# A change to a kernel

A Trainium2 kernel in raw Bass. Each change is traced through the code before it is run; then its result is given, and at the end why.

## The inputs

The reference program's inputs, by name, type and shape:

~~~text
x: float32 [64, 64, 256]
ctx_2048: float32 [64, 64, 256]
itok_BxS_0_1023: int32 [64, 64]
mask_BxS2_bk0: bool [64, 64]
L0_ffn_gate_w: float32 [32, 256]
L0_ffn_gate_bias: float32 [32]
L0_ffn_w1: float32 [32, 256, 128]
L0_ffn_w2: float32 [32, 128, 256]
L0_ffn_w3: float32 [32, 256, 128]
L0_ffn_shared_gate: float32 [256, 256]
L0_ffn_shared_up: float32 [256, 256]
L0_ffn_shared_down: float32 [256, 256]
L1_xattn_Wh: float32 [2, 128, 128]
L1_xattn_wg_w: float32 [256, 256]
L1_xattn_wo_w: float32 [256, 256]
L1_xattn_gn_gamma: float32 [256]
L1_xattn_gn_beta: float32 [256]
L1_ffn_in_gamma: float32 [256]
L1_ffn_in_beta: float32 [256]
L1_ffn_agg_w: float32 [256, 256]
L1_ffn_agg_b: float32 [256]
L1_ffn_pn_gamma: float32 [256]
L1_ffn_pn_beta: float32 [256]
L1_ffn_d1_w: float32 [256, 1024]
L1_ffn_d1_b: float32 [1024]
L1_ffn_d2_w: float32 [1024, 256]
L1_ffn_d2_b: float32 [256]
L1_ffn_bc_w: float32 [256, 256]
L1_ffn_bc_b: float32 [256]
L1_ffn_gate_w: float32 [256, 256]
L1_ffn_gate_b: float32 [256]
L1_ffn_out_gamma: float32 [256]
L1_ffn_out_beta: float32 [256]
L2_xattn_W_kvc: float32 [256, 64]
L2_xattn_W_dq: float32 [256, 96]
L2_xattn_W_uq: float32 [96, 2048]
L2_xattn_W_qr: float32 [96, 1024]
L2_xattn_W_uk: float32 [64, 2048]
L2_xattn_W_kr: float32 [64, 64]
L2_xattn_W_uv: float32 [64, 2048]
L2_xattn_W_o: float32 [2048, 256]
L2_ffn_w1: float32 [704, 256]
L2_ffn_w2: float32 [704, 256]
L2_ffn_w3: float32 [256, 704]
L3_xattn_gamma: float32 []
L3_ffn_gate_w: float32 [8, 256]
L3_ffn_w1: float32 [8, 256, 176]
L3_ffn_w2: float32 [8, 176, 256]
L3_ffn_w3: float32 [8, 256, 176]
L3_ffn_sw1: float32 [256, 176]
L3_ffn_sw2: float32 [176, 256]
L3_ffn_sw3: float32 [256, 176]
~~~

## The kernel

This version passes the check below. Parts that the changes do not touch are left out, as marked.

~~~python
from contextlib import ExitStack
import numpy as np
import concourse.bass as bass
from concourse import mybir
ALU = mybir.AluOpType
ACT = mybir.ActivationFunctionType
AX = mybir.AxisListType
F32 = mybir.dt.float32
BF16 = mybir.dt.bfloat16
I32 = mybir.dt.int32
U32 = mybir.dt.uint32
U8 = mybir.dt.uint8
P = 128
B, S, D = 64, 64, 256
N = B * S
NT = N // P
DK = D // P
LN_EPS = 1e-5
NEG = -1e30
# ... lines 20 to 25 stand in the diff
HID2, EPS2 = 704, 1e-8
H3 = 8
DQ3 = S // H3
E3, HID3, TOP3, SCALE3 = 8, 176, 2, 2.5
HH3 = HID3 // 2
T3 = N * TOP3 // P + E3 - 1
ROW3 = D + 1
LANES = 2
CREDIT = LANES
WIDE = 4
def ready(t, lanes=LANES):
    return t + 1 + lanes
def freed(t):
    return t + 1
def loaded(i):
    return 16 * i + 16
# ... lines 42 to 45 left out
def settle(eng, passed):
    eng.sem_inc(passed, 1)
class Chain:
    def __init__(self, eng, sem, start=0):
        self.eng, self.sem, self.start, self.n = eng, sem, start, 0
    def link(self, ins):
        self.n += 1
        ins.then_inc(self.sem, 1)
        self.eng.wait_ge(self.sem, self.start + self.n)
# ... lines 55 to 63 left out
    def put(name, v, rows=slice(0, P)):
# ... lines 65 to 89 left out
def open_sems(nc, ctx, names):
    OPENED.append(names)
    got = {n: nc.alloc_semaphore(f"{n}_{len(OPENED)}") for n in names.split()}
    HELD.extend(got.values())
    return got
# ... lines 95 to 98 left out
def give_credit(pool, sems, names, step=1):
    for n in names.split():
        pool.sem_inc(sems[n], CREDIT * step)
# ... lines 102 to 105 left out
def at_tile(ap, t):
    return ap[:, bass.ds(t, 1), :].rearrange("p a n -> p (a n)")
RSQRT_SEED = 0x5F3759DF
def finish_stats(nc, c, tag, eps=LN_EPS, src=None, mean=None, rstd=None):
    src, mean, rstd = src or c.bn, mean or c.mean, rstd or c.rstd
    with ExitStack() as ctx:
        s = open_sems(nc, ctx, f"{tag}_chain {tag}_half_set")
        block = ctx.enter_context(nc.Block())
# ... lines 114 to 135 left out
        def _(pool):
            nc.gpsimd.memset(c.minus_half[:, :], -0.5).then_inc(s[f"{tag}_half_set"], 1)
# ... lines 138 to 140 left out
def transpose_tile(nc, c, bank, src):
    for k in range(DK):
        last = nc.tensor.transpose(bank[:, k * P:(k + 1) * P], src[:, k * P:(k + 1) * P], c.ident)
    return last
# ... lines 145 to 150 left out
def stage_first(nc, c):
    with ExitStack() as ctx:
        CH = 4
        s = open_sems(nc, ctx, "consts_loaded " + " ".join(f"x_loaded{n}" for n in range(CH)))
        block = ctx.enter_context(nc.Block())
        xt = c.d["x"].rearrange("(n p) d -> p n d", p=P)
        @block.sync
        def _(sp):
            for n in range(CH):
                sp.dma_start(c.x[:, 8 * n:8 * n + 8, :], xt[:, 8 * n:8 * n + 8, :]).then_inc(s[f"x_loaded{n}"], 16)
            sp.dma_start(c.const[:, :], c.d["const"]).then_inc(s["consts_loaded"], 16)
            sp.wait_ge(s["consts_loaded"], 16)
        @block.vector
        def _(dve):
            for n in range(CH):
                dve.wait_ge(s[f"x_loaded{n}"], 16)
                for t in range(8 * n, 8 * n + 8):
                    nc.vector.bn_stats(c.bn[:, t, :], c.x[:, t, :])
def stage_l0_attention(nc, c):
    with ExitStack() as ctx:
        sb = lambda n, sh, dt=F32: ctx.enter_context(nc.sbuf_tensor(n, sh, dt))
# ... lines 172 to 185 left out
        block = ctx.enter_context(nc.Block())
        ctx_d = c.d["ctx"]
        ITER_LINKS = 6 * WIDE
        def feat(j): return c.bank[2 * j]
# ... lines 190 to 193 left out
        def _(sp):
# ... lines 195 to 199 left out
            for b in range(2):
                src = c.d["mask"].rearrange("(t b) k -> b t k", b=2)[b:b + 1].broadcast_to([64, NT, S // 4])
# ... lines 202 to 257 left out
                    transpose_tile(nc, c, feat(j)[:, D:2 * D], ctx_in[:, j, :]).then_inc(s["feat_ready"], 1)
# ... lines 259 to 294 left out
        def _(act):
# ... lines 296 to 300 left out
            with act.Fori(0, NT // WIDE) as i:
                for j in range(WIDE):
# ... lines 303 to 305 left out
                    act.copy(fT[:, j, :, :].rearrange("p k n -> p (k n)"), feat(j)[:, :]).then_inc(s["feat_copied"], 1)
                for j in range(WIDE):
# ... lines 308 to 312 left out
                    act.copy(kraw[64:P, j, :], keys(j)[64:P, 0:P]).then_inc(s["key_copied"], 1)
# ... lines 314 to 329 left out
                for j in range(WIDE):
# ... lines 331 to 333 left out
                    act.copy(probT[:, j, :], att(j)[:, 0:P]).then_inc(s["probT_copied"], 1)
# ... lines 335 to 375 left out
def add_and_stats(nc, c, ch, t, psum, scale, done):
    ch.link(nc.vector.scalar_tensor_tensor(out=at_tile(c.x, t), in0=psum, scalar=scale, in1=at_tile(c.x, t),
                                           op0=ALU.mult, op1=ALU.add))
    ch.link(nc.vector.bn_stats(at_tile(c.bn, t), at_tile(c.x, t)))
    ch.eng.sem_inc(done, 1)
def token_loop(i, lanes=LANES):
    return [(j, i * lanes + j) for j in range(lanes)]
def stage_l0_shared(nc, c):
    with ExitStack() as ctx:
        sb = lambda n, sh, dt=F32: ctx.enter_context(nc.sbuf_tensor(n, sh, dt))
        wgu = sb("wgu", [P, DK, 2 * FS0]); wd = sb("wd", [P, FS0 // P, D]); wg = sb("wgate", [P, DK, E0])
        xn = sb("xn_b", [P, WIDE, D]); xT = sb("xT_b", [P, WIDE, DK, P])
        sig = sb("sig_b", [P, WIDE, D]); hT = sb("hT_b", [P, WIDE, D]); zero = sb("zero_b", [P, 1024])
        s = open_sems(nc, ctx, "b_weights zero_set zeroed xn_ready feat_ready feat_copied hid_ready sig_ready "
                      "hT_ready logit_ready logit_copied down_ready x_done b_chain "
                      + " ".join(f"xn_stored{j}" for j in range(WIDE)))
        block = ctx.enter_context(nc.Block())
        def hid(j): return c.bank[2 * j]
        def feat(j): return c.bank[2 * j + 1][:, 0:D]
        def logit(j): return c.bank[2 * j + 1][:, 0:E0]
        def down(j): return c.bank[2 * j + 1][:, D:2 * D]
        @block.sync
        def _(sp):
            for dst, src in ((wg[:, :, :], c.d["g0w"]), (wgu[:, :, 0:FS0], c.d["s0g"]),
# ... lines 400 to 415 stand in the diff
        def _(pool):
            nc.gpsimd.memset(zero[:, :], 0.0).then_inc(s["zero_set"], 1)
            give_credit(pool, s, "xn_ready feat_ready feat_copied hid_ready sig_ready hT_ready logit_ready "
                        "logit_copied down_ready x_done", WIDE // CREDIT)
            for j in range(WIDE):
                pool.sem_inc(s[f"xn_stored{j}"], 16)
        @block.tensor
        def _(pe):
            pe.wait_ge(s["b_weights"], 64)
            with pe.Fori(0, NT // WIDE) as i:
                for j, t in token_loop(i, WIDE):
                    pe.wait_ge(s["xn_ready"], ready(t, WIDE))
                    pe.wait_ge(s["x_done"], freed(t))
                    transpose_tile(nc, c, feat(j), xn[:, j, :]).then_inc(s["feat_ready"], 1)
                for j, t in token_loop(i, WIDE):
                    pe.wait_ge(s["feat_copied"], ready(t, WIDE))
                    pe.wait_ge(s["hT_ready"], freed(t))
# ... lines 433 to 436 left out
                    last.then_inc(s["hid_ready"], 1)
# ... lines 438 to 441 left out
                for j, t in token_loop(i, WIDE):
                    pe.wait_ge(s["hT_ready"], ready(t, WIDE))
# ... lines 444 to 447 left out
                    last.then_inc(s["down_ready"], 1)
        @block.scalar
        def _(act):
            with act.Fori(0, NT // WIDE) as i:
                for j, t in token_loop(i, WIDE):
                    act.wait_ge(s["feat_ready"], ready(t, WIDE))
                    act.wait_ge(s["logit_ready"], freed(t))
                    act.copy(xT[:, j, :, :].rearrange("p k n -> p (k n)"), feat(j)[:, 0:D]).then_inc(s["feat_copied"], 1)
                for j, t in token_loop(i, WIDE):
                    act.wait_ge(s["hid_ready"], ready(t, WIDE))
                    act.wait_ge(s["hT_ready"], freed(t))
                    nc.scalar.activation(sig[:, j, :], hid(j)[:, 0:D], ACT.Sigmoid).then_inc(s["sig_ready"], 1)
                    act.wait_ge(s["logit_ready"], ready(t, WIDE))
                    nc.scalar.activation(at_tile(c.score0, t), logit(j)[:, 0:E0],
                                         ACT.Sigmoid).then_inc(s["logit_copied"], 1)
        @block.vector
        def _(dve):
            with dve.Fori(0, NT // WIDE) as i:
# ... lines 466 to 470 left out
                for j, t in token_loop(i, WIDE):
                    dve.wait_ge(s["sig_ready"], ready(t, WIDE))
                    dve.wait_ge(s["down_ready"], freed(t))
                    ch.link(nc.vector.tensor_tensor(sig[:, j, :], hid(j)[:, 0:D], sig[:, j, :], ALU.mult))
                    nc.vector.tensor_tensor(hT[:, j, :], hid(j)[:, D:2 * D], sig[:, j, :],
                                            ALU.mult).then_inc(s["hT_ready"], 1)
                for j, t in token_loop(i, WIDE):
                    dve.wait_ge(s["down_ready"], ready(t, WIDE))
# ... lines 479 to 481 left out
def stage_l0_route(nc, c):
    with ExitStack() as ctx:
        sb = lambda n, sh, dt=F32: ctx.enter_context(nc.sbuf_tensor(n, sh, dt))
# ... lines 485 to 491 left out
        s = open_sems(nc, ctx, "r_bias r_chain r_chosen r_counts r_iota")
        block = ctx.enter_context(nc.Block())
        @block.sync
        def _(sp):
            sp.dma_start(bias[:, :], c.d["g0b"].broadcast_to([P, E0])).then_inc(s["r_bias"], 16)
# ... lines 497 to 597 left out
def stage_l0_slots(nc, c):
    with ExitStack() as ctx:
        sb = lambda n, sh, dt=F32: ctx.enter_context(nc.sbuf_tensor(n, sh, dt))
# ... lines 601 to 603 left out
        s = open_sems(nc, ctx, "s_zero s_iota hot_ready cols_ready hot_used s_done s_chain")
        block = ctx.enter_context(nc.Block())
        acc = c.bank[0][0:CAP0, 0:E0 * 6]
        @block.gpsimd
        def _(pool):
            give_credit(pool, s, "hot_ready cols_ready hot_used")
            nc.gpsimd.memset(zeros[:, :], 0.0).then_inc(s["s_zero"], 1)
        @block.scalar
        def _(act):
            with act.Fori(0, NT // LANES) as i:
                for j, t in token_loop(i):
                    act.wait_ge(s["hot_used"], freed(t))
                    act.copy(cols[:, j, :], c.slot_cols[:, bass.ds(t, 1), :, :].rearrange(
                        "p a e n -> p (a e n)")).then_inc(s["cols_ready"], 1)
# ... lines 618 to 643 left out
        def _(pe):
            pe.wait_ge(s["s_zero"], 1)
            nc.tensor.matmul(acc, zeros[:, 0:CAP0], zeros[:, :], start=True, stop=False, skip_group_check=True)
            with pe.Fori(0, NT // LANES) as i:
                for j, t in token_loop(i):
                    pe.wait_ge(s["hot_ready"], ready(t))
                    pe.wait_ge(s["cols_ready"], ready(t))
                    for e in range(E0):
                        last = nc.tensor.matmul(acc[:, 6 * e:6 * e + 6], hot[:, j, e, :], cols[:, j, 6 * e:6 * e + 6],
                                                start=False, stop=False, skip_group_check=True)
                    last.then_inc(s["hot_used"], 1)
            nc.tensor.matmul(acc, zeros[:, 0:CAP0], zeros[:, :], start=False, stop=True,
                             skip_group_check=True).then_inc(s["s_done"], 1)
# ... lines 657 to 817 stand in the diff
        wg = sb("wg_c", [P, DK, D]); xn = sb("xn_c", [P, WIDE, D]); xT = sb("xT_c", [P, WIDE, DK, P])
        zeros = sb("zeros_c", [P, P]); padded = sb("padded", [S, H1, 3 * S])
        s = open_sems(nc, ctx, "c_weights c_zero xn_ready feat_ready feat_copied gate_ready gate_copied used_ready "
                      "sum_done c_chain padded_ready mixT_ready")
        block = ctx.enter_context(nc.Block())
        total = c.bank[7][0:S, 0:H1 * S]
        def feat(j): return c.bank[j][:, 0:D]
        def gate(j): return c.bank[j][:, D:2 * D]
        @block.sync
        def _(sp):
            sp.dma_start(wg[:, :, :], c.d["wg"].rearrange("(k p) n -> p k n", p=P)).then_inc(s["c_weights"], 16)
        @block.gpsimd
        def _(pool):
            give_credit(pool, s, "xn_ready feat_ready feat_copied gate_ready gate_copied used_ready", WIDE // CREDIT)
            nc.gpsimd.memset(zeros[:, :], 0.0).then_inc(s["c_zero"], 1)
            nc.gpsimd.memset(padded[:, :, :], 0.0).then_inc(s["c_zero"], 1)
        @block.tensor
        def _(pe):
# ... lines 836 to 838 left out
            with pe.Fori(0, NT // WIDE) as i:
                for j, t in token_loop(i, WIDE):
                    pe.wait_ge(s["xn_ready"], ready(t, WIDE))
                    pe.wait_ge(s["gate_copied"], freed(t))
                    transpose_tile(nc, c, feat(j), xn[:, j, :]).then_inc(s["feat_ready"], 1)
                for j, t in token_loop(i, WIDE):
                    pe.wait_ge(s["feat_copied"], ready(t, WIDE))
# ... lines 846 to 855 left out
            nc.tensor.matmul(total, zeros[:, 0:S], zeros[:, :], start=False, stop=True,
                             skip_group_check=True).then_inc(s["sum_done"], 1)
# ... lines 858 to 865 left out
        def _(act):
            with act.Fori(0, NT // WIDE) as i:
                for j, t in token_loop(i, WIDE):
                    act.wait_ge(s["feat_ready"], ready(t, WIDE))
                    act.wait_ge(s["used_ready"], freed(t))
                    act.copy(xT[:, j, :, :].rearrange("p k n -> p (k n)"), feat(j)[:, 0:D]).then_inc(s["feat_copied"], 1)
                for j, t in token_loop(i, WIDE):
                    act.wait_ge(s["gate_ready"], ready(t, WIDE))
                    nc.scalar.activation(at_tile(c.gate1, t), gate(j)[:, 0:D], ACT.Relu).then_inc(s["gate_copied"], 1)
# ... lines 875 to 889 left out
def stage_l1_mix(nc, c):
    with ExitStack() as ctx:
        sb = lambda n, sh, dt=F32: ctx.enter_context(nc.sbuf_tensor(n, sh, dt))
        wo = sb("wo_m", [P, DK, D]); gamma = sb("gn_gamma", [P, D]); beta = sb("gn_beta", [P, D])
        bn = sb("bn_m", [P, WIDE, 6]); mv = sb("mv_m", [P, WIDE, 2]); ve = sb("ve_m", [P, WIDE]); rs = sb("rs_m", [P, WIDE])
        y = sb("y_m", [P, WIDE, D]); yT = sb("yT_m", [P, WIDE, D])
        s = open_sems(nc, ctx, "m_weights mixed_ready var_ready rstd_ready y_ready yT_ready yT_copied out_ready "
                      "x_done mix_chain dve_passed")
        block = ctx.enter_context(nc.Block())
        LINKS = 6
        def mixed(j): return c.bank[2 * j]
        def turned(j): return c.bank[2 * j + 1][:, 0:D]
        def out(j): return c.bank[2 * j + 1][:, D:2 * D]
        @block.sync
        def _(sp):
            sp.dma_start(wo[:, :, :], c.d["wo"].rearrange("(k p) n -> p k n", p=P)).then_inc(s["m_weights"], 16)
            sp.dma_start(gamma[:, :], c.d["gng"].broadcast_to([P, D])).then_inc(s["m_weights"], 16)
            sp.dma_start(beta[:, :], c.d["gnb"].broadcast_to([P, D])).then_inc(s["m_weights"], 16)
# ... lines 908 to 936 left out
        def _(act):
            with act.Fori(0, NT // WIDE) as i:
                for j, t in token_loop(i, WIDE):
                    act.wait_ge(s["yT_ready"], ready(t, WIDE))
                    act.wait_ge(s["out_ready"], freed(t))
                    act.copy(yT[:, j, :], turned(j)[:, 0:D]).then_inc(s["yT_copied"], 1)
# ... lines 943 to 969 left out
                    nc.vector.tensor_tensor(y[:, j, :], y[:, j, :], at_tile(c.gate1, t), ALU.mult).then_inc(s["y_ready"], 1)
# ... lines 971 to 979 left out
def stage_l1_think(nc, c):
    with ExitStack() as ctx:
        sb = lambda n, sh, dt=F32: ctx.enter_context(nc.sbuf_tensor(n, sh, dt))
        M = B
# ... lines 984 to 988 left out
        bn = sb("bn_t", [M, 6]); mv = sb("mv_t", [M, 2]); ve = sb("ve_t", [M, 1]); rs = sb("rs_t", [M, 1])
# ... lines 990 to 993 left out
        block = ctx.enter_context(nc.Block())
# ... lines 995 to 1092 left out
def stage_l1_broadcast(nc, c):
    with ExitStack() as ctx:
        sb = lambda n, sh, dt=F32: ctx.enter_context(nc.sbuf_tensor(n, sh, dt))
# ... lines 1096 to 1098 left out
        bn = sb("bn_g", [P, WIDE, 6]); mv = sb("mv_g", [P, WIDE, 2]); ve = sb("ve_g", [P, WIDE]); rs = sb("rs_g", [P, WIDE])
# ... lines 1100 to 1102 left out
        block = ctx.enter_context(nc.Block())
        LINKS = 8
        def feat(j): return c.bank[2 * j]
# ... lines 1106 to 1134 left out
                    transpose_tile(nc, c, feat(j), xn[:, j, :]).then_inc(s["feat_ready"], 1)
# ... lines 1136 to 1204 left out
        sb = lambda n, sh, dt=F32: ctx.enter_context(nc.sbuf_tensor(n, sh, dt))
# ... lines 1206 to 1226 left out
            def _(sp):
                for dst, src in ((wdq[:, :, :], c.d["wdq"].rearrange("(k p) n -> p k n", p=P)), (wuqT[:, :, :], c.d["wuqT"]),
                                 (wukT[:, :, :], c.d["wukT"]), (wuvT[:, :, :], c.d["wuvT"]), (wqr[:, :, :], c.d["wqr"]),
                                 (wo[:, :, :], c.d["wo2"]), (seg_i[:, :], c.d["seg"])):
                    sp.dma_start(dst, src).then_inc(s["l_weights"], 16)
                sp.wait_ge(s["l_weights"], 112)
# ... lines 1233 to 1255 left out
            def _(dve):
                ch = Chain(dve, s["seg_chain"])
                dve.wait_ge(s["l_weights"], 112)
                ch.link(nc.vector.tensor_copy(seg[:, :], seg_i[:, :]))
                nc.vector.tensor_scalar(seg_lo[:, :], seg[:, :], float(LOOKBACK), None, ALU.subtract)
        block = ctx.enter_context(nc.Block())
        def run(eng, ahead, behind, after=lambda t, j: None):
# ... lines 1263 to 1315 left out
                transpose_tile(nc, c, bank(j, 0), xn[:, j, :]).then_inc(s["feat_ready"], 1)
# ... lines 1317 to 1474 left out
def stage_l2_ternary(nc, c):
    with ExitStack() as ctx:
        sb = lambda n, sh, dt=F32: ctx.enter_context(nc.sbuf_tensor(n, sh, dt))
# ... lines 1478 to 1485 left out
        with ExitStack() as pre:
# ... lines 1487 to 1499 left out
            def _(pool):
                nc.gpsimd.memset(raw12[:, :, :, HID2:HW], 0.0).then_inc(s["q_zero"], 1)
                nc.gpsimd.memset(raw3[:, FT2 - 1, :], 0.0).then_inc(s["q_zero"], 1)
                nc.gpsimd.memset(ones[:, :], 1.0).then_inc(s["q_zero"], 1)
            @block.tensor
            def _(pe):
                pe.wait_ge(s["q_zero"], 3)
                pe.wait_ge(s["q_sums"], 3)
                nc.tensor.matmul(c.bank[0][:, 0:3], ones[:, :], ab[:, :], start=True, stop=True).then_inc(s["q_total"], 1)
            @block.vector
            def _(dve):
# ... lines 1511 to 1521 left out
                for n in range(3):
                    src = raw12[:, :, n, :] if n < 2 else raw3[:, :, :]
# ... lines 1524 to 1529 left out
        block = ctx.enter_context(nc.Block())
        def feat(j): return c.bank[4 * j]
# ... lines 1532 to 1536 left out
        def turned(j, f):
            bank = c.bank[4 * j + (1 if f < 4 else 3)]
            return bank[0:min(P, HID2 - f * P), (f % 4) * P:(f % 4 + 1) * P]
        def out(j):
            return c.bank[4 * j + 2][:, 0:D]
# ... lines 1542 to 1571 left out
        def _(pe):
            def features(t, j):
                pe.wait_ge(s["xn_ready"], ready(t))
                pe.wait_ge(s["feat_copied"], freed(t))
                transpose_tile(nc, c, feat(j), xn[:, j, :]).then_inc(s["feat_ready"], 1)
# ... lines 1577 to 1586 left out
            def turn(t, j):
                pe.wait_ge(s["h_ready"], ready(t))
                for f in range(FT2):
                    last = nc.tensor.transpose(turned(j, f), sig[:, j, f * P:min(HID2, f * P + P)], c.ident)
                last.then_inc(s["turned_ready"], 1)
# ... lines 1592 to 1617 left out
        def _(act):
# ... lines 1619 to 1622 left out
            def sigmoid(t, j):
                act.wait_ge(s["up_ready"], ready(t))
                act.wait_ge(s["turned_ready"], freed(t))
                for n, hidden, src in up_chunks(j)[0:2]:
                    last = nc.scalar.activation(sig[:, j, hidden], src, ACT.Sigmoid)
                last.then_inc(s["sig_ready"], 1)
# ... lines 1629 to 1648 left out
        def _(dve):
# ... lines 1650 to 1658 left out
            def hidden(t, j):
                dve.wait_ge(s["sig_ready"], ready(t))
                for n, cols, src in up_chunks(j)[2:4]:
                    last = v.tensor_tensor(sig[:, j, cols], src, sig[:, j, cols], ALU.mult)
                last.then_inc(s["h_ready"], 1)
# ... lines 1664 to 1667 left out
            def add(t, j):
                dve.wait_ge(s["down_ready"], ready(t))
                add_and_stats(nc, c, Chain(dve, s["add_chain"], 2 * t), t, out(j), 1.0, s["x_done"])
# ... lines 1671 to 1690 left out
def stage_l3_attention(nc, c):
    with ExitStack() as ctx:
        sb = lambda n, sh, dt=F32: ctx.enter_context(nc.sbuf_tensor(n, sh, dt))
        R = 9 * DQ3
        BUF, LEAD, QU = 4, 2, 4
# ... lines 1696 to 1699 left out
        rows = sb("rows_3", [8 * H3, BUF, P], BF16)
# ... lines 1701 to 1714 left out
        block = ctx.enter_context(nc.Block())
# ... lines 1716 to 1727 left out
        def wait(eng, sem, count):
            if not (isinstance(count, int) and count <= 0):
                eng.wait_ge(s[sem], count)
# ... lines 1731 to 1805 left out
        def _(pool):
# ... lines 1807 to 1811 left out
            def values(a):
# ... lines 1813 to 1847 left out
            def finish(a):
# ... lines 1849 to 1885 left out
        def _(pe):
# ... lines 1887 to 1916 left out
            def read(a, i):
# ... lines 1918 to 1929 left out
                for lt in ((None,) if i in SUMMED else range(DK)):
                    for r in range(4):
                        src = es[:, slot(i, r), :] if lt is None else e[:, slot(i, r), lt, :]
# ... lines 1933 to 2057 left out
def stage_l3_gate(nc, c):
    with ExitStack() as ctx:
        sb = lambda n, sh, dt=F32: ctx.enter_context(nc.sbuf_tensor(n, sh, dt))
# ... lines 2061 to 2063 left out
        block = ctx.enter_context(nc.Block())
        XNS, FEATS = WIDE, 4
        feat = lambda t: c.bank[t % FEATS][:, 0:D]
        logitsT = lambda i: c.bank[FEATS + i % 2][0:E3, :]
        scores = c.bank[FEATS + 2][:, 0:WIDE * E3]
        def wait(eng, sem, count):
            if count > 0:
                eng.wait_ge(s[sem], count)
        @block.sync
        def _(sp):
            sp.dma_start(wg[:, :, :], c.d["g3w"].rearrange("(k p) n -> p k n", p=P)).then_inc(s["g3_loaded"], 16)
            for k in range(DK):
                rows = slice(k * P, (k + 1) * P)
# ... lines 2077 to 2081 left out
            for n in range(2):
                rows = slice(n * HH3, (n + 1) * HH3)
# ... lines 2084 to 2088 left out
        def _(pe):
            def features(t):
                pe.wait_ge(s["xn_ready"], t + 1)
                wait(pe, "feat_copied", t + 1 - FEATS)
                transpose_tile(nc, c, feat(t), xn[:, t % XNS, :]).then_inc(s["feat_ready"], 1)
# ... lines 2094 to 2100 left out
            def turn(i):
# ... lines 2102 to 2118 left out
        def _(act):
            def copy(t):
                act.wait_ge(s["feat_ready"], t + 1)
                act.copy(c.xT3[:, t, :], feat(t)).then_inc(s["feat_copied"], 1)
            def sigmoid(i):
                act.wait_ge(s["logit_ready"], i + 1)
                wait(act, "score_turned", i - 1)
                nc.scalar.activation(scoreT[:, i % 2, :], logitsT(i), ACT.Sigmoid).then_inc(s["score_ready"], 1)
# ... lines 2127 to 2148 left out
        sb = lambda n, sh, dt=F32: ctx.enter_context(nc.sbuf_tensor(n, sh, dt))
# ... lines 2150 to 2158 left out
        block = ctx.enter_context(nc.Block())
# ... lines 2160 to 2162 left out
        def _(pool):
            nc.gpsimd.iota(number[:, :], pattern=[[1, T3]], base=0, channel_multiplier=0,
                           allow_small_or_imprecise_dtypes=True).then_inc(s["r3_iota"], 1)
            for k in range(TOP3):
                nc.gpsimd.iota(c.home3[:, :, k], pattern=[[P, NT]], base=k * N,
                               channel_multiplier=1).then_inc(s["r3_iota"], 1)
        @block.tensor
        def _(pe):
            pe.wait_ge(s["r3_chosen"], 1)
            nc.tensor.matmul(c.bank[0][:, 0:NT * E3], before_b[:, :], mask_b[:, :, :].rearrange("p t e -> p (t e)"),
                             start=True, stop=True)
            nc.tensor.matmul(c.bank[1][:, 0:NT * E3], ones_b[:, :], mask_b[:, :, :].rearrange("p t e -> p (t e)"),
                             start=True, stop=True).then_inc(s["r3_counted"], 1)
# ... lines 2176 to 2236 left out
def stage_l3_experts(nc, c):
    with ExitStack() as ctx:
        sb = lambda n, sh, dt=F32: ctx.enter_context(nc.sbuf_tensor(n, sh, dt))
# ... lines 2240 to 2243 left out
        sig = sb("sig_3", [P, 2, HID3]); hid = sb("hid_3", [P, 2, HID3]); hT = sb("hT_3", [HH3, 2, 2 * P])
        y = sb("y_3", [P, GOT, D]); parts = sb("parts_y3", [P, SUMS, TOP3, D])
        ring = lambda name, n: [f"{name}{j}" for j in range(n)]
# ... lines 2247 to 2251 left out
        block = ctx.enter_context(nc.Block())
        gates = lambda u: c.bank[u % 2]
        turned = lambda u: c.bank[2 + u % 2][0:HH3, 0:2 * P]
        feat = lambda n: c.bank[4 + n % 2][:, 0:D]
        out = lambda u: c.bank[6 + u % 2][:, 0:D]
        ot = c.d["out"].rearrange("(n p) d -> p n d", p=P)
        def wait(eng, sem, count):
            if count > 0:
                eng.wait_ge(s[sem], count)
# ... lines 2261 to 2303 left out
        def _(pe):
# ... lines 2305 to 2308 left out
            def hidden(u):
                wait(pe, "hid_ready", u - 1)
                if not routed(u):
                    src, w = lambda k: c.xT3[:, tile(u), k * P:(k + 1) * P], lambda k: c.w13_3[:, k, E3, :]
                else:
                    n = u - FIRST
                    pe.wait_ge(s["xT_ready"], n + 1)
                    src = lambda k: xT[:, n % 3, k * P:(k + 1) * P]
# ... lines 2317 to 2320 left out
            def turn(u):
# ... lines 2322 to 2326 left out
            def features(n):
                pe.wait_ge(s[got_in[n % GOT]], 16 * (n // GOT) + 16)
                wait(pe, "xT_ready", n - 1)
                transpose_tile(nc, c, feat(n), got[:, n % GOT, 0:D]).then_inc(s["feat_ready"], 1)
            def down(u):
# ... lines 2332 to 2350 left out
        def _(act):
            def sigmoid(u):
                act.wait_ge(s["hidden_ready"], u + 1)
                wait(act, "hid_ready", u - 1)
                nc.scalar.activation(sig[:, u % 2, :], gates(u)[:, 0:HID3], ACT.Sigmoid).then_inc(s["sig_ready"], 1)
            def copy(u):
                act.wait_ge(s["turned_ready"], u + 1)
                wait(act, "down_ready", u - 1)
                act.copy(hT[:, u % 2, :], turned(u)).then_inc(s["hT_ready"], 1)
            def features(n):
                act.wait_ge(s["feat_ready"], n + 1)
                wait(act, "hidden_ready", FIRST + n - 2)
                act.copy(xT[:, n % 3, :], feat(n)).then_inc(s["xT_ready"], 1)
# ... lines 2364 to 2378 left out
        def _(dve):
# ... lines 2380 to 2385 left out
            def product(u):
# ... lines 2387 to 2392 left out
            def finish(u):
# ... lines 2394 to 2396 left out
                else:
                    n = u - FIRST
                    wait(dve, y_out[n % GOT], 16 * (n // GOT))
# ... lines 2400 to 2477 left out
def build_program(nc, d):
# ... lines 2479 to 2482 left out
    with ExitStack() as ctx:
        sb = lambda n, sh, dt=F32: ctx.enter_context(nc.sbuf_tensor(n, sh, dt))
        c.bank = [ctx.enter_context(nc.psum_tensor(f"bank{k}", [P, 512], F32)) for k in range(8)]
        c.x = sb("x_all", [P, NT, D])
        c.bn = sb("bn_all", [P, NT, 6])
        c.mean = sb("mean_all", [P, NT])
        c.rstd = sb("rstd_all", [P, NT])
        c.small = sb("small", [P, 5, NT])
        c.minus_half = sb("minus_half", [P, NT])
# ... lines 2492 to 2498 stand in the diff
        c.xn_rows = nc.dram_tensor("xn_rows", (NX, D), F32, kind="Internal").ap()
        c.q_parts = nc.dram_tensor("q_parts", (3, DQ3, B * H3, D), BF16, kind="Internal").ap()
        c.k_parts = nc.dram_tensor("k_parts", (DQ3, 3, B * H3, D), BF16, kind="Internal").ap()
        c.decay, c.lower = part("decay"), part("lower")
        c.cos_one = part("one")
        stage_first(nc, c)
        layers(nc, c)
def lay_out(inputs):
    f = {k: np.asarray(v) for k, v in inputs.items()}
    a = {
        "x": f["x"].reshape(N, D),
        "ctx": f["ctx_2048"].reshape(N, D),
        "ctx_cols": f["ctx_2048"].reshape(NT, P, DK, P).transpose(0, 3, 2, 1),
        "mask": f["mask_BxS2_bk0"].view(np.int32),
        "seg": f["itok_BxS_0_1023"].reshape(NT, P).T,
        "const": constants(),
        "wh": f["L1_xattn_Wh"],
        "whT": f["L1_xattn_Wh"].transpose(0, 2, 1),
        "wkvc": f["L2_xattn_W_kvc"],
        "wkvcT": f["L2_xattn_W_kvc"].T,
# ... lines 2519 to 2525 stand in the diff
    }
    for n in ("in_gamma", "in_beta", "agg_b", "pn_gamma", "pn_beta", "d1_b", "d2_b", "bc_b", "gate_b",
              "out_gamma", "out_beta"):
        a["f1_" + n] = f["L1_ffn_" + n].reshape(1, -1)
    a["f1_d1_b"] = f["L1_ffn_d1_b"].reshape(HID1 // P, P).T
    for n in ("agg_w", "d1_w", "d2_w", "bc_w", "gate_w"):
        a["f1_" + n] = f["L1_ffn_" + n]
    a.update({
        "wdq": f["L2_xattn_W_dq"],
        "wuqT": f["L2_xattn_W_uq"].reshape(QC, H2, HD2).transpose(2, 1, 0),
        "wukT": f["L2_xattn_W_uk"].reshape(KVC, H2, HD2).transpose(2, 1, 0),
        "wuvT": f["L2_xattn_W_uv"].reshape(KVC, H2, HD2).transpose(2, 1, 0),
        "wqr": f["L2_xattn_W_qr"].reshape(QC, H2, R2),
# ... lines 2539 to 2557 left out
~~~

## The check

Each version is built for the chip and then run in the instruction-level simulator with its race detector on. The run must end, and the outputs must be finite and agree with the reference within bounds. A version can fail by a data race, a semaphore race, a deadlock, NaN or inf, wrong values, a read of memory that it has not written, or a refusal by the build. The simulator fills memory that was never written with NaN and refuses most reads of bytes that still belong to an earlier tile. The race detector takes semaphore waits and drains, with what follows from them, as order. Queue order serves between TensorE's matmuls and transposes, except in the row-tile case below; on another engine it does not order a compute instruction's write after an earlier compute instruction's read, whatever the distance. It also counts as data races, when nothing orders them, two engines on one PSUM bank and 32-partition quadrant, reads included; two matmuls from different row tiles of one tiling mode into one bank and quadrant; and two Pool instructions in which different Q7 cores both read or both write the same 16 partitions, the cores being counted from each operand's start partition. A wait on an engine's compute instruction covers its earlier compute instructions. Most reads of SBUF or PSUM bytes last written under another tensor's name are refused, padding included.

## Change 1, to the kernel above

~~~diff
--- before.py
+++ after.py
@@ -20,6 +20,7 @@
 E0, TOP0, G0, TG0, F0, FS0, SCALE0 = 32, 4, 4, 2, 128, 256, 2.0
 CAP0 = 2 * (256 * TOP0 // E0)
 NX = N + CAP0
+PAIRS0 = E0 // 2
 H1, HD1, GN_EPS = 2, 128, 1e-3
 EPS1, STEPS1, HID1 = 1e-6, 4, 1024
 H2, HD2, KVC, QC, R2, LOOKBACK = 16, 128, 64, 96, 64, 8
@@ -400,16 +401,17 @@
                              (wgu[:, :, FS0:2 * FS0], c.d["s0u"]), (wd[:, :, :], c.d["s0d"])):
                 sp.dma_start(dst, src.rearrange("(k p) n -> p k n", p=P)).then_inc(s["b_weights"], 16)
             sp.wait_ge(s["zero_set"], 1)
-            for n in range(8):
-                sp.dma_start(c.moe[512 * n:512 * n + 512, :].rearrange("(p r) d -> p (r d)", r=4),
-                             zero[:, :]).then_inc(s["zeroed"], 16)
-            sp.dma_start(c.moe[N:NX, :], zero[0:CAP0, 0:D]).then_inc(s["zeroed"], 16)
+            for moe in c.moe:
+                for n in range(8):
+                    sp.dma_start(moe[512 * n:512 * n + 512, :].rearrange("(p r) d -> p (r d)", r=4),
+                                 zero[:, :]).then_inc(s["zeroed"], 16)
+                sp.dma_start(moe[N:NX, :], zero[0:CAP0, 0:D]).then_inc(s["zeroed"], 16)
             sp.dma_start(c.xn_rows[N:NX, :], zero[0:CAP0, 0:D]).then_inc(s["zeroed"], 16)
             with sp.Fori(0, NT // WIDE) as i:
                 for j, t in token_loop(i, WIDE):
                     sp.wait_ge(s["xn_ready"], ready(t, WIDE))
                     sp.dma_start(c.xn_rows[bass.ds(t * P, P), :], xn[:, j, :]).then_inc(s[f"xn_stored{j}"], 16)
-            sp.wait_ge(s["zeroed"], 160)
+            sp.wait_ge(s["zeroed"], 304)
             for j in range(WIDE):
                 sp.wait_ge(s[f"xn_stored{j}"], 16 * (NT // WIDE) + 16)
         @block.gpsimd
@@ -657,161 +659,172 @@
 def stage_l0_experts(nc, c):
     with ExitStack() as ctx:
         sb = lambda n, sh, dt=F32: ctx.enter_context(nc.sbuf_tensor(n, sh, dt))
-        L = 4
-        w13 = sb("w13", [P, L, 2, DK, F0]); w2 = sb("w2e", [P, L, D])
-        idx = sb("idx", [CAP0, L], I32); xg = sb("xg", [CAP0, L, D]); xgT = sb("xgT", [P, L, DK * CAP0])
-        sig = sb("sig_e", [P, L, CAP0]); hT = sb("hT_e", [P, L, CAP0]); y = sb("y_e", [CAP0, L, D])
-        lane_sems = {n: [f"{n}{j}" for j in range(L)] for n in ("w_loaded", "gathered", "added")}
-        s = open_sems(nc, ctx, "idx_ready feat_ready feat_copied hid_ready sig_ready hT_ready down_ready y_ready add_done "
-                      "e_chain pool_passed pe_passed " + " ".join(sum(lane_sems.values(), [])))
+        W, XG, XT, Y = 4, 6, 3, 4
+        w13 = sb("w13", [P, W, 2, DK, 2 * F0]); w2 = sb("w2e", [P, W, 2, D])
+        idx = sb("idx", [P, PAIRS0], I32); weight = sb("weight_e", [P, PAIRS0])
+        xg = sb("xg", [P, XG, D]); xT = sb("xgT", [P, XT, D])
+        sig = sb("sig_e", [P, 2, F0]); hid = sb("hid_e", [P, 2, F0]); hT = sb("hT_e", [P, 2, P]); y = sb("y_e", [P, Y, D])
+        ring = lambda name, n: [f"{name}{j}" for j in range(n)]
+        w_loaded, gathered = ring("w_loaded", W), ring("gathered", XG)
+        s = open_sems(nc, ctx, "idx_ready feat_ready xT_ready hidden_ready sig_ready e_chain hid_ready turned_ready hT_ready "
+                      "down_ready y_ready added0 added1 " + " ".join(w_loaded + gathered))
         block = ctx.enter_context(nc.Block())
-        def feat(j): return c.bank[4 * (j % 2)]
-        def hid(j): return c.bank[4 * (j % 2) + 1]
-        def down(j): return c.bank[4 * (j % 2) + 2]
-        def done(e):
-            return e + 1 + L
-        def reusable(e, lanes=L):
-            return e + 1 + L - lanes
-        def pairs(i):
-            return [[(j, i * L + j) for j in (first, first + 1)] for first in range(0, L, 2)]
+        gates = lambda g: c.bank[g % 2]
+        turned = lambda g: c.bank[2 + g % 2][:, 0:P]
+        feat = lambda g: c.bank[4 + g % 2][:, 0:D]
+        out = lambda g: c.bank[6 + g % 2][:, 0:D]
+        half_of = lambda a: slice(CAP0 * a, CAP0 * a + CAP0)
+        def wait(eng, sem, count):
+            if count > 0:
+                eng.wait_ge(s[sem], count)
         @block.sync
         def _(sp):
-            with sp.Fori(0, E0 // L) as i:
-                for pair in pairs(i):
-                    for j, e in pair:
-                        sp.wait_ge(s["down_ready"], reusable(e))
-                        for n, name in enumerate(("e0w1", "e0w3")):
-                            sp.dma_start(w13[:, j, n, :, :], c.d[name][bass.ds(e, 1)].rearrange(
-                                "a (k p) f -> p (a k) f", p=P)).then_inc(s[f"w_loaded{j}"], 16)
-                        sp.dma_start(w2[:, j, :], c.d["e0w2"][bass.ds(e, 1)].rearrange(
-                            "a f d -> f (a d)")).then_inc(s[f"w_loaded{j}"], 16)
+            for g in range(PAIRS0):
+                wait(sp, "down_ready", g + 1 - W)
+                sp.dma_start(w13[:, g % W, :, :, :].rearrange("p a k n -> p (a k n)"),
+                             c.d["e0w13"][g]).then_inc(s[w_loaded[g % W]], 16)
+                sp.dma_start(w2[:, g % W, :, :].rearrange("p a n -> p (a n)"),
+                             c.d["e0w2"][g]).then_inc(s[w_loaded[g % W]], 16)
         @block.gpsimd
         def _(pool):
-            for n in ("idx_ready", "feat_ready", "feat_copied", "hid_ready", "sig_ready", "hT_ready", "down_ready",
-                      "y_ready", "add_done"):
-                pool.sem_inc(s[n], L)
-            def gather(pair):
-                for j, e in pair:
-                    pool.wait_ge(s["idx_ready"], done(e))
-                    pool.wait_ge(s["feat_ready"], reusable(e))
-                    settle(pool, s["pool_passed"])
-                    nc.gpsimd.indirect_dma_start(
-                        out=xg[:, j, :], out_offset=None, in_=c.xn_rows[:, :],
-                        in_offset=bass.IndirectOffsetOnAxis(ap=idx[:, j:j + 1], axis=0),
-                    ).then_inc(s[f"gathered{j}"], 16)
-            def add(pair, i):
-                for j, e in pair:
-                    pool.wait_ge(s["y_ready"], done(e))
-                    settle(pool, s["pool_passed"])
-                    nc.gpsimd.indirect_dma_start(
-                        out=c.moe[:, :], out_offset=bass.IndirectOffsetOnAxis(ap=idx[:, j:j + 1], axis=0),
-                        in_=y[:, j, :], in_offset=None, compute_op=ALU.add, oob_is_err=True,
-                        bounds_check=NX - 1,
-                    ).then_inc(s[f"added{j}"], 16)
-                    pool.wait_ge(s[f"added{j}"], loaded(i))
-                    pool.sem_inc(s["add_done"], 1)
-            last = E0 // L - 1
-            gather(pairs(0)[0])
-            with pool.Fori(0, last) as i:
-                gather(pairs(i)[1])
-                add(pairs(i)[0], i)
-                gather(pairs(i + 1)[0])
-                add(pairs(i)[1], i)
-            gather(pairs(last)[1])
-            add(pairs(last)[0], last)
-            add(pairs(last)[1], last)
+            def gather(g):
+                wait(pool, "feat_ready", g + 1 - XG)
+                nc.gpsimd.indirect_dma_start(
+                    out=xg[:, g % XG, :], out_offset=None, in_=c.xn_rows[:, :],
+                    in_offset=bass.IndirectOffsetOnAxis(ap=idx[:, g:g + 1], axis=0),
+                ).then_inc(s[gathered[g % XG]], 16)
+            def add(g, a):
+                pool.wait_ge(s["y_ready"], g + 1)
+                wait(pool, f"added{a}", 16 * g)
+                nc.gpsimd.indirect_dma_start(
+                    out=c.moe[a][:, :], out_offset=bass.IndirectOffsetOnAxis(ap=c.slot_token[:, 2 * g + a:2 * g + a + 1], axis=0),
+                    in_=y[half_of(a), g % Y, :], in_offset=None, compute_op=ALU.add, oob_is_err=True,
+                    bounds_check=NX - 1,
+                ).then_inc(s[f"added{a}"], 16)
+            pool.wait_ge(s["idx_ready"], 1)
+            for g in range(XG - 1):
+                gather(g)
+            for g in range(PAIRS0):
+                if g + XG - 1 < PAIRS0:
+                    gather(g + XG - 1)
+                for a in range(2):
+                    add(g, a)
+            for a in range(2):
+                pool.wait_ge(s[f"added{a}"], 16 * PAIRS0)
         @block.tensor
         def _(pe):
-            def turn(pair, i):
-                for j, e in pair:
-                    pe.wait_ge(s[f"gathered{j}"], loaded(i))
-                    pe.wait_ge(s["feat_copied"], reusable(e, 2))
-                    settle(pe, s["pe_passed"])
-                    for k in range(DK):
-                        last = nc.tensor.transpose(feat(j)[:, k * CAP0:(k + 1) * CAP0], xg[:, j, k * P:(k + 1) * P],
-                                                   c.ident[0:CAP0, 0:CAP0])
-                    last.then_inc(s["feat_ready"], 1)
-            def products(pair, i):
-                for j, e in pair:
-                    pe.wait_ge(s["feat_copied"], done(e))
-                    pe.wait_ge(s[f"w_loaded{j}"], 48 * i + 48)
-                    pe.wait_ge(s["hT_ready"], reusable(e, 2))
-                    for n in range(2):
-                        for k in range(DK):
-                            last = nc.tensor.matmul(hid(j)[:, n * CAP0:(n + 1) * CAP0], w13[:, j, n, k, :],
-                                                    xgT[:, j, k * CAP0:(k + 1) * CAP0],
-                                                    start=(k == 0), stop=(k == DK - 1))
-                    last.then_inc(s["hid_ready"], 1)
-                for j, e in pair:
-                    pe.wait_ge(s["hT_ready"], done(e))
-                    pe.wait_ge(s["y_ready"], reusable(e, 2))
-                    nc.tensor.matmul(down(j)[0:CAP0, 0:D], hT[:, j, :], w2[:, j, :],
-                                     start=True, stop=True).then_inc(s["down_ready"], 1)
-            with pe.Fori(0, E0 // L) as i:
-                for pair in pairs(i):
-                    turn(pair, i)
-                    products(pair, i)
+            def features(g):
+                pe.wait_ge(s[gathered[g % XG]], 16 * (g // XG) + 16)
+                wait(pe, "xT_ready", g - 1)
+                transpose_tile(nc, c, feat(g), xg[:, g % XG, :]).then_inc(s["feat_ready"], 1)
+            def hidden(g):
+                pe.wait_ge(s["xT_ready"], g + 1)
+                pe.wait_ge(s[w_loaded[g % W]], 32 * (g // W) + 32)
+                wait(pe, "hid_ready", g - 1)
+                for k in range(DK):
+                    for a in range(2):
+                        last = nc.tensor.matmul(gates(g)[half_of(a), 0:2 * F0],
+                                                xT[:, g % XT, k * P + CAP0 * a:k * P + CAP0 * a + CAP0],
+                                                w13[:, g % W, a, k, :], start=(k == 0), stop=(k == DK - 1),
+                                                skip_group_check=True)
+                last.then_inc(s["hidden_ready"], 1)
+            def turn(g):
+                pe.wait_ge(s["hid_ready"], g + 1)
+                wait(pe, "hT_ready", g - 1)
+                nc.tensor.transpose(turned(g), hid[:, g % 2, :], c.ident).then_inc(s["turned_ready"], 1)
+            def down(g):
+                pe.wait_ge(s["hT_ready"], g + 1)
+                wait(pe, "y_ready", g - 1)
+                for a in range(2):
+                    last = nc.tensor.matmul(out(g)[half_of(a), :], hT[:, g % 2, half_of(a)], w2[:, g % W, a, :],
+                                            start=True, stop=True, skip_group_check=True)
+                last.then_inc(s["down_ready"], 1)
+            features(0)
+            features(1)
+            for g in range(PAIRS0 + 2):
+                if g < PAIRS0:
+                    hidden(g)
+                if 1 <= g <= PAIRS0:
+                    turn(g - 1)
+                if g + 2 < PAIRS0:
+                    features(g + 2)
+                if g >= 2:
+                    down(g - 2)
         @block.scalar
         def _(act):
-            with act.Fori(0, E0 // L) as i:
-                for pair in pairs(i):
-                    for j, e in pair:
-                        act.wait_ge(s["feat_ready"], done(e))
-                        act.wait_ge(s["hid_ready"], reusable(e))
-                        act.copy(xgT[:, j, :], feat(j)[:, 0:DK * CAP0]).then_inc(s["feat_copied"], 1)
-                    for j, e in pair:
-                        act.wait_ge(s["hid_ready"], done(e))
-                        act.wait_ge(s["hT_ready"], reusable(e))
-                        nc.scalar.activation(sig[:, j, :], hid(j)[:, 0:CAP0], ACT.Sigmoid).then_inc(s["sig_ready"], 1)
+            def features(g):
+                act.wait_ge(s["feat_ready"], g + 1)
+                wait(act, "hidden_ready", g + 1 - XT)
+                act.copy(xT[:, g % XT, :], feat(g)).then_inc(s["xT_ready"], 1)
+            def sigmoid(g):
+                act.wait_ge(s["hidden_ready"], g + 1)
+                wait(act, "hid_ready", g - 1)
+                nc.scalar.activation(sig[:, g % 2, :], gates(g)[:, 0:F0], ACT.Sigmoid).then_inc(s["sig_ready"], 1)
+            def copy(g):
+                act.wait_ge(s["turned_ready"], g + 1)
+                wait(act, "down_ready", g - 1)
+                act.copy(hT[:, g % 2, :], turned(g)).then_inc(s["hT_ready"], 1)
+            features(0)
+            features(1)
+            for g in range(PAIRS0 + 1):
+                if g < PAIRS0:
+                    sigmoid(g)
+                if g >= 1:
+                    copy(g - 1)
+                if g + 2 < PAIRS0:
+                    features(g + 2)
         @block.vector
         def _(dve):
-            def indices(pair):
-                for j, e in pair:
-                    dve.wait_ge(s["add_done"], reusable(e))
-                    nc.vector.tensor_copy(idx[:, j:j + 1], c.slot_token[:, bass.ds(e, 1)]).then_inc(s["idx_ready"], 1)
-            def compute(pair):
-                for j, e in pair:
-                    ch = Chain(dve, s["e_chain"], e)
-                    dve.wait_ge(s["sig_ready"], done(e))
-                    dve.wait_ge(s["down_ready"], reusable(e))
-                    ch.link(nc.vector.tensor_tensor(sig[:, j, :], hid(j)[:, 0:CAP0], sig[:, j, :], ALU.mult))
-                    nc.vector.tensor_tensor(hT[:, j, :], hid(j)[:, CAP0:2 * CAP0], sig[:, j, :],
-                                            ALU.mult).then_inc(s["hT_ready"], 1)
-                for j, e in pair:
-                    dve.wait_ge(s["down_ready"], done(e))
-                    dve.wait_ge(s["add_done"], reusable(e))
-                    nc.vector.tensor_scalar(y[:, j, :], down(j)[0:CAP0, 0:D], c.slot_weight[:, bass.ds(e, 1)], None,
-                                            ALU.mult).then_inc(s["y_ready"], 1)
-            last = E0 // L - 1
-            indices(pairs(0)[0])
-            with dve.Fori(0, last) as i:
-                indices(pairs(i)[1])
-                compute(pairs(i)[0])
-                indices(pairs(i + 1)[0])
-                compute(pairs(i)[1])
-            indices(pairs(last)[1])
-            compute(pairs(last)[0])
-            compute(pairs(last)[1])
+            v = nc.vector
+            def product(g):
+                dve.wait_ge(s["sig_ready"], g + 1)
+                wait(dve, "turned_ready", g - 1)
+                v.tensor_tensor(sig[:, g % 2, :], gates(g)[:, 0:F0], sig[:, g % 2, :], ALU.mult).then_inc(s["e_chain"], 1)
+                dve.wait_ge(s["e_chain"], g + 1)
+                v.scalar_tensor_tensor(out=hid[:, g % 2, :], in0=gates(g)[:, F0:2 * F0], scalar=weight[:, g:g + 1],
+                                       in1=sig[:, g % 2, :], op0=ALU.mult, op1=ALU.mult).then_inc(s["hid_ready"], 1)
+            def finish(g):
+                dve.wait_ge(s["down_ready"], g + 1)
+                for a in range(2):
+                    wait(dve, f"added{a}", 16 * (g + 1 - Y))
+                v.tensor_copy(y[:, g % Y, :], out(g)).then_inc(s["y_ready"], 1)
+            for a in range(2):
+                v.tensor_copy(weight[half_of(a), :], c.slot_weight[:, a::2])
+                last = v.tensor_copy(idx[half_of(a), :], c.slot_token[:, a::2])
+            last.then_inc(s["idx_ready"], 1)
+            dve.wait_ge(s["idx_ready"], 1)
+            for g in range(PAIRS0 + 2):
+                if g < PAIRS0:
+                    product(g)
+                if g >= 2:
+                    finish(g - 2)
 def stage_add_experts(nc, c):
     with ExitStack() as ctx:
-        rows = ctx.enter_context(nc.sbuf_tensor("moe_in", [P, NT, D], F32))
-        CH = 4
-        s = open_sems(nc, ctx, "m_chain " + " ".join(f"m_loaded{n}" for n in range(CH)))
+        rows = ctx.enter_context(nc.sbuf_tensor("moe_in", [P, 2, NT, D], F32))
+        CH = 8
+        W = NT // CH
+        s = open_sems(nc, ctx, "m_chain m_summed " + " ".join(f"m_loaded{n}" for n in range(CH)))
         block = ctx.enter_context(nc.Block())
-        src = c.moe[0:N, :].rearrange("(n p) d -> p n d", p=P)
-        W = NT // CH
         @block.sync
         def _(sp):
             for n in range(CH):
-                sp.dma_start(rows[:, W * n:W * n + W, :], src[:, W * n:W * n + W, :]).then_inc(s[f"m_loaded{n}"], 16)
+                for a in range(2):
+                    sp.dma_start(rows[:, a, W * n:W * n + W, :], c.moe[a][0:N, :].rearrange(
+                        "(n p) d -> p n d", p=P)[:, W * n:W * n + W, :]).then_inc(s[f"m_loaded{n}"], 16)
+        @block.gpsimd
+        def _(pool):
+            for t in range(NT):
+                if t % W == 0:
+                    pool.wait_ge(s[f"m_loaded{t // W}"], 32)
+                nc.gpsimd.tensor_tensor(rows[:, 0, t, :], rows[:, 0, t, :], rows[:, 1, t, :],
+                                        ALU.add).then_inc(s["m_summed"], 1)
         @block.vector
         def _(dve):
-            for n in range(CH):
-                dve.wait_ge(s[f"m_loaded{n}"], 16)
-                with dve.Fori(W * n, W * n + W) as t:
-                    ch = Chain(dve, s["m_chain"], t)
-                    ch.link(nc.vector.tensor_tensor(at_tile(c.x, t), at_tile(c.x, t), at_tile(rows, t), ALU.add))
-                    nc.vector.bn_stats(at_tile(c.bn, t), at_tile(c.x, t))
+            for t in range(NT):
+                dve.wait_ge(s["m_summed"], t + 1)
+                nc.vector.tensor_tensor(c.x[:, t, :], c.x[:, t, :], rows[:, 0, t, :], ALU.add).then_inc(s["m_chain"], 1)
+                dve.wait_ge(s["m_chain"], t + 1)
+                nc.vector.bn_stats(c.bn[:, t, :], c.x[:, t, :])
 def stage_l1_scores(nc, c):
     with ExitStack() as ctx:
         sb = lambda n, sh, dt=F32: ctx.enter_context(nc.sbuf_tensor(n, sh, dt))
@@ -2492,7 +2505,7 @@
         c.const = sb("const_sb", [P, CONST_W])
         part = lambda n: c.const[:, CONSTS[n][0]:CONSTS[n][1]]
         c.ident, c.cos, c.sin, c.before, c.iota = (part(n) for n in ("ident", "cos", "sin", "before", "iota"))
-        c.moe = nc.dram_tensor("moe_rows", (NX, D), F32, kind="Internal").ap()
+        c.moe = [nc.dram_tensor(f"moe_rows{a}", (NX, D), F32, kind="Internal").ap() for a in range(2)]
         c.think_rows = nc.dram_tensor("think_rows", (B, D), F32, kind="Internal").ap()
         c.rows3 = nc.dram_tensor("rows3", (T3 * P, ROW3), F32, kind="Internal").ap()
         c.y3 = nc.dram_tensor("y3", (TOP3 * N + T3 * P, D), F32, kind="Internal").ap()
@@ -2519,7 +2532,9 @@
         "wkr": f["L2_xattn_W_kr"],
         "g0w": f["L0_ffn_gate_w"].T,
         "g0b": f["L0_ffn_gate_bias"].reshape(1, E0),
-        "e0w1": f["L0_ffn_w1"], "e0w2": f["L0_ffn_w2"], "e0w3": f["L0_ffn_w3"],
+        "e0w13": np.concatenate([f["L0_ffn_w1"], f["L0_ffn_w3"]], axis=2).reshape(
+            PAIRS0, 2, DK, P, 2 * F0).transpose(0, 3, 1, 2, 4).reshape(PAIRS0, P, -1),
+        "e0w2": f["L0_ffn_w2"].reshape(PAIRS0, 2, F0, D).transpose(0, 2, 1, 3).reshape(PAIRS0, F0, -1),
         "s0g": f["L0_ffn_shared_gate"], "s0u": f["L0_ffn_shared_up"], "s0d": f["L0_ffn_shared_down"],
         "wg": f["L1_xattn_wg_w"], "wo": f["L1_xattn_wo_w"],
         "gng": f["L1_xattn_gn_gamma"].reshape(1, D), "gnb": f["L1_xattn_gn_beta"].reshape(1, D),
~~~

### Trace

1. Hunks in order.
   - `PAIRS0 = E0 // 2` = 16.
   - Shared stage: zeroing covers two DRAM tensors in the list `c.moe`. The final wait becomes 304.
   - `stage_l0_experts`: rewritten over 16 expert pairs, unrolled, with rings W=4, XG=6, XT=3, Y=4, banks 0 to 7 and new semaphores. `idx` and `weight` are filled once.
   - `stage_add_experts`: `rows` becomes [P, 2, 32, 256]. Pool sums the two halves, then DVE adds to `c.x` and runs bn_stats.
   - `c.moe` becomes `moe_rows0` and `moe_rows1`.
   - `lay_out`: packed `e0w13` and `e0w2` replace three arrays.

2. Zeroing. Each `moe` gets 8 + 1 DMAs, so two give 18, and `xn_rows[N:NX]` adds one. 19 × 16 = 304, which matches `sp.wait_ge(s["zeroed"], 304)`. Rows 0..4095 come from 8 × 512 and rows 4096..4159 from the extra DMA (CAP0 = 2·(1024//32) = 64). Both tensors are fully written before the stage ends.

3. Weight layout. w1 and w3 joined on axis 2 give [32, 256, 256]. The reshape to (16, 2, 2, 128, 256) and transpose (0,3,1,2,4) give, per pair, partition p with order a, k, n, which is 1024 values. The destination `w13[:, g % W, :, :, :]`, flattened as a, k, n, is 2·2·256 = 1024. For w2, (16, 128, 2, 256) flattens to 512, and the destination is 2·256. Columns 0:128 are w1, the sigmoid side, and 128:256 are w3, as the old `n` order had it. The layouts agree.

4. Index setup. `idx[half_of(a), :]` takes `c.slot_token[:, a::2]`: 16 columns, experts a, a+2, ..., 30+a. Column g of half a is therefore expert 2g+a. `weight` follows the same rule. Each copy has one input, so the two-input quadrant hazard does not arise; for a=1 the output starts at partition 64 and the input at 0. Four copies cover all 128 partitions. The last one increments `idx_ready`, and a wait on it covers the earlier three. DVE also waits on it before reading `weight`, and Pool before `gather(0)`.

5. Does the add's direct index `c.slot_token[:, 2 * g + a:2 * g + a + 1]` work? The old code always copied into the I32 tile `idx`. The declaration of `slot_token` is in left-out lines, so its dtype cannot be confirmed. If it is I32, the column holds the token rows of expert 2g+a on partitions 0..63, 64 rows matching `y[half_of(a), g % Y, :]`. For a=1 the data start at partition 64 and the indices at 0. The pairing is element by element, and the Trainium skill does not say that the starts must match. This remains an open risk rather than a shown fault.

6. Matmul shapes. `transpose_tile` puts xg [128 slots, 256] into feat [128 features, 2 × 128 slots]. `xT[:, g % XT, k*P+64a : +64]` is a 64-column stationary operand and the moving operand is [128, 256], so the output is `gates(g)[64a:64a+64, 0:256]`, 1 KiB of a bank. The order is k=0 a=0, k=0 a=1, k=1 a=0, k=1 a=1. Does the second start clear the first half's bits? The Trainium skill's PSUM page limits the clear to the quadrants written. Half 0 uses quadrants 0 and 1, half 1 uses 2 and 3, so both sums survive. Every operand contracts 128 rows, so no two row tiles meet in a bank.

7. Product and down. `hid` = w3 part × weight × (w1 part × sigmoid). The weight is per slot row on partition p and it commutes with the down product, so moving it before `down` changes only rounding. Turning hid [128 slots, 128] gives [128 f, 128 slots]; `hT[:, g % 2, half_of(a)]` times `w2[:, g % W, a, :]` gives [64, 256] at the right half. `scalar_tensor_tensor` has only one PSUM input, and its SBUF inputs both start at partition 0.

8. Two-deep rings, at g=2 and g=9.
   - `hidden(2)` waits `hid_ready` 1: product(0), itself behind sigmoid(0), has left bank 0. At g=9 it waits 8, so product(7) is complete.
   - ACT `sigmoid(9)` waits `hid_ready` 8 before writing `sig[1]`. Product(9) waits `turned_ready` 8, so turn(7) has read `hid[1]`.
   - The in-place sig write and its reader are separated by `dve.wait_ge(s["e_chain"], g + 1)`.
   - `turn(9)` waits `hT_ready` 8, and `copy(9)` waits `down_ready` 8.
   - `down(9)` waits `y_ready` 8, so finish(7) has left bank 7.
   ACT and DVE reads of `gates` are ordered through `sig_ready`, so they do not collide on the bank.

9. Longer rings.
   - PE `features(9)` waits `xT_ready` 8, freeing bank 5.
   - ACT `features(9)` waits `hidden_ready` 7, so hidden(6), the last reader of xT slot 0, is done.
   - gather(9), slot 3, waits `feat_ready` 4: features(3) is done. Its PE reader waits 16·1+16 = 32.
   - SP at g=9, slot 1, waits `down_ready` 6, so down(5) and the earlier hidden(5) are done. PE waits 32·2+32 = 96 from three rounds of two DMAs, the full total.
   - finish(9), slot 1, waits both `added` semaphores at 96, so adds 0..5 have read `y`.

10. Scatter ordering. `wait(pool, f"added{a}", 16 * g)` lets one accumulate per tensor be in flight, so no increments mix. The two halves of a pair may hit one token concurrently, but in different DRAM tensors. Within one DMA the 64 indices come from one expert, with the same uniqueness as the old per-expert add; how empty slots are indexed is left out. The final waits at 256 land every add before the block ends.

11. Deadlock trial.
    - PE: f0 f1, h0 f2, h1 t0 f3, h2 t1 f4 d0, h3 t2 f5 d1.
    - ACT: f0 f1, s0 f2, s1 c0 f3, s2 c1 f4. c0 needs t0, which needs product(0), which needs s0: available.
    - DVE: p0, p1, p2, finish 0. p2 needs `turned_ready` 1.
    - Pool: gathers 0..4 run first, then gather(5), add(0). gather(6) needs features(0). Of Pool's work, PE f(5) needs only gather(5). In the middle, f(g+2) needs the gather issued after add(g-4), whose down ran at PE trip g-2.
    - Tail: PE g=16 does turn(15), down(14), and g=17 does down(15). ACT g=16 copies 15, DVE g=16 and 17 finish 14 and 15. All waits are met; there is no cycle.

12. Add stage. W = 4. Each `m_loaded{n}` gets two DMAs and Pool waits 32, so both have landed. Pool's operands are SBUF fp32 at partition 0, and each core stays in its own partitions. DVE waits `m_summed` t+1 before reading `rows[:, 0, t, :]`, for t = 0 through 31, and `m_chain` t+1 separates the `c.x` write from bn_stats. `at_tile` was needed only for the register index.

13. Space. The expert tiles come to 16384+8192+6144+3072+1024·3+4096 bytes plus two 64-byte tiles, about 40 KiB. `moe_in` grows to 64 KiB. The persistent total cannot be formed since allocations are left out; the visible x takes 32 KiB and the rest of that stage is small. Semaphores go from 24 to 23 in the experts and from 5 to 10 in the add; their release is in left-out lines.

14. Weighing. No race, cycle or wrong layout appears in the printed lines. The remaining doubts are the dtype of `slot_token` as a direct index, the partition offset between index and data, and space. The riskiest new access is the accumulate into `moe_rows{a}`; `wait(pool, f"added{a}", 16 * g)` together with the separate tensors closes its ordering. The forecast is a pass.

Verdict before the run: it passes the check (chance of passing: 80 in 100).

### Result

The version passed the check. It also gave the right result on a Trainium2 chip.

## Why change 1 passed

A near version deadlocked:

~~~text
DeadlockException: Deadlock detected!
simulate(): machine quiescent with 6 timeline(s) still parked — deadlock:
  Core 0: PE waits for PL, PL waits for DVE, DVE waits for PE.
  The program has branches, so an instruction said to be still to come may never run.
  Core 0: PE is stuck at I-2268 (EventSemaphore, just before kernel.py:144): gathered0_8 (Sem193) is 16 and must be >= 32. PL I-2031 (DMACopy, kernel.py:692) would add 16, but comes 5 instructions after I-2022, where PL is stuck; 2 more instructions would add to it.
[cut]
~~~

From that version to this one:

~~~diff
--- before.py
+++ after.py
@@ -660,5 +660,5 @@
     with ExitStack() as ctx:
         sb = lambda n, sh, dt=F32: ctx.enter_context(nc.sbuf_tensor(n, sh, dt))
-        W, XG, XT, Y = 4, 4, 3, 4
+        W, XG, XT, Y = 4, 6, 3, 4
         w13 = sb("w13", [P, W, 2, DK, 2 * F0]); w2 = sb("w2e", [P, W, 2, D])
         idx = sb("idx", [P, PAIRS0], I32); weight = sb("weight_e", [P, PAIRS0])
~~~

The pass rests on how far Pool's gathers run ahead, because Pool alternates gathers with adds that need PE's later work.

PE's trip g runs `features(g + 2)` before `down(g - 2)`. Pool's trip g runs `gather(g + XG - 1)` before `add(g, a)`. Gather n therefore stands behind add(n-XG). That add needs `y_ready` n-XG+1, which needs down(n-XG).

With `XG` = 6, features(n) runs in PE trip n-2 and needs down(n-6), which ran in trip n-4. Gathers 0 to 4 precede the loop and gather(5) opens trip 0, so no early add blocks them.

With `XG` = 4, only gathers 0 to 2 come first. gather(3) opens trip 0 and gather(4) follows add(0). PE at g=2 issues features(4) before down(0), so the cycle closes. The message agrees: `gathered0_8` is 16 and must be >= 32, and 16·(4//4)+16 = 32. The missing gather is likely gather(4); the "2 more" are then 8 and 12. PL's park is likely add(0) on `y_ready`, and DVE's finish(0) on `down_ready`, as the message's ring PE, PL, DVE implies.

The deciding rule comes from the code, confirmed by the message: each engine meets its waits in program order, so a gather placed after an add cannot feed a `features` that precedes that add's `down`.

The trace in hindsight. The forecast was right. Step 11 decided it: "f(g+2) needs the gather issued after add(g-4), whose down ran at PE trip g-2" is exactly the margin that `XG` = 6 gives and 4 lacks. Recounted: gather(g+2) stands in Pool trip g-3, and down(g-4) in PE trip g-2. Steps 5, 10 and 13 touched left-out lines: the dtype of `c.slot_token`, the indices of empty slots, the space total and the release of semaphores. The pass settles that the direct index, with data at partition 64 and indices at 0, works in the simulator and on the chip, and that space suffices. The riskiest access named in step 14 was the accumulate, while the near version broke at the gather ring.

To carry over. When a ring is filled by a queue that also carries work dependent on the consumer, compare the place of each fill behind its blocking add with the consumer's order, for the actual ring depth.
